# Weight quantisation divided between the scalar and vector engines, with warm-up matmuls added on the tensor engine

A Trainium2 kernel in raw Bass, reviewed for correctness before it was run.

## The reference

~~~python
import numpy as np
import jax
import jax.numpy as jnp
def _softmax(x, axis=-1):
    return jax.nn.softmax(x, axis=axis)
def _gelu(x):
    return jax.nn.gelu(x, approximate=True)
def _silu(x):
    return jax.nn.silu(x)
def _sigmoid(x):
    return jax.nn.sigmoid(x)
def _layernorm(x, axis=-1, eps=1e-05):
    m = jnp.mean(x, axis=axis, keepdims=True)
    v = jnp.var(x, axis=axis, keepdims=True)
    return (x - m) / jnp.sqrt(v + eps)
def _scatter_add(tgt, idx, src, axis=0):
    return tgt.at[idx].add(src)
def _segment_sum(src, seg, n):
    return jax.ops.segment_sum(src, seg, n)
kernel_name = 'mk_adj_preln_d2_adj_r2_5a0926'
def setup_inputs(seed: int=0):
    np.random.seed(seed)
    _w = jnp.asarray
    def _rec_inputs():
        import jax
        import jax.numpy as jnp
        _gk = jax.random.key(seed)
        x = 0.5 + 0.2887 * jax.random.normal(jax.random.fold_in(_gk, 1), (2048, 512), jnp.float32)
        _a = jax.random.bernoulli(jax.random.fold_in(_gk, 2), 0.00390625, (2048, 2048))
        _a = jnp.logical_or(_a, jnp.eye(2048, dtype=bool))
        _af = _a.astype(jnp.float32)
        _af = _af * jax.random.uniform(jax.random.fold_in(_gk, 3), (2048, 2048), jnp.float32, 0.05, 1)
        adj = _af
        return (x, adj)
    x, adj = _rec_inputs()
    def _L0_gnn_setup():
        import jax, jax.numpy as jnp
        import numpy as np
        NBITS = 4
        N_NODES = 4096
        IN_F = 512
        OUT_F = 512
        def _act_quant(x, alpha, b):
            n = float(2 ** b - 1)
            xd = x / alpha
            xc = jnp.minimum(xd, 1.0)
            xq = jnp.round(xc * n) / n
            return xq * alpha
        def _weight_quant(w, alpha, b):
            n = float(2 ** b - 1)
            wd = w / alpha
            wc = jnp.clip(wd, -1.0, 1.0)
            wq = jnp.round(jnp.abs(wc) * n) / n * jnp.sign(wc)
            return wq * alpha
        key = jax.random.key(seed)
        k1, k2, k3 = jax.random.split(key, 3)
        stdv = 1.0 / np.sqrt(OUT_F)
        inp = {'input': jax.random.uniform(k1, (N_NODES, IN_F), dtype=jnp.float32), 'adj': jax.random.uniform(k2, (N_NODES, N_NODES), dtype=jnp.float32), 'adj_scaling_factor': jnp.float32(2.0), 'weight': jax.random.uniform(k3, (IN_F, OUT_F), minval=-stdv, maxval=stdv, dtype=jnp.float32), 'wgt_alpha': jnp.float32(3.0), 'act_alpha': jnp.float32(1.0), 'act_alpha2': jnp.float32(1.0)}
        return inp
    _L0_gnn_all = _L0_gnn_setup()
    _L0_gnn_in = {k: v for k, v in _L0_gnn_all.items() if k in ('adj_scaling_factor', 'weight', 'wgt_alpha', 'act_alpha', 'act_alpha2')}
    del _L0_gnn_all
    def _L1_gnn_setup():
        import jax, jax.numpy as jnp
        import numpy as np
        N = 4096
        D = 512
        def adjacent_mat(adj):
            adj = adj + jnp.eye(adj.shape[0], dtype=adj.dtype)
            deg = jnp.sum(adj, axis=1)
            dinv = jnp.where(deg > 0, deg ** (-0.5), 0.0).astype(adj.dtype)
            return dinv[:, None] * adj * dinv[None, :]
        key = jax.random.key(seed)
        k1, k2 = jax.random.split(key)
        x = jax.random.normal(k1, (N, D), dtype=jnp.float32)
        Coefficient2 = 1e-08 * jnp.ones((N, N), dtype=jnp.float32)
        A = jax.random.uniform(k2, (N, N), dtype=jnp.float32)
        return {'x': x, 'Coefficient2': Coefficient2, 'A': A}
    _L1_gnn_all = _L1_gnn_setup()
    _L1_gnn_in = {k: v for k, v in _L1_gnn_all.items() if k in ()}
    del _L1_gnn_all
    return {'x': x, 'adj': adj, 'L0_gnn_adj_scaling_factor': _L0_gnn_in['adj_scaling_factor'], 'L0_gnn_weight': _L0_gnn_in['weight'], 'L0_gnn_wgt_alpha': _L0_gnn_in['wgt_alpha'], 'L0_gnn_act_alpha': _L0_gnn_in['act_alpha'], 'L0_gnn_act_alpha2': _L0_gnn_in['act_alpha2']}
def reference(x, adj, L0_gnn_adj_scaling_factor, L0_gnn_weight, L0_gnn_wgt_alpha, L0_gnn_act_alpha, L0_gnn_act_alpha2):
    import jax
    import jax.numpy as jnp
    def _L0_gnn_ref(input, adj, adj_scaling_factor, weight, wgt_alpha, act_alpha, act_alpha2):
        import jax, jax.numpy as jnp
        import numpy as np
        NBITS = 4
        N_NODES = 4096
        IN_F = 512
        OUT_F = 512
        def _act_quant(x, alpha, b):
            n = float(2 ** b - 1)
            xd = x / alpha
            xc = jnp.minimum(xd, 1.0)
            xq = jnp.round(xc * n) / n
            return xq * alpha
        def _weight_quant(w, alpha, b):
            n = float(2 ** b - 1)
            wd = w / alpha
            wc = jnp.clip(wd, -1.0, 1.0)
            wq = jnp.round(jnp.abs(wc) * n) / n * jnp.sign(wc)
            return wq * alpha
        bit = NBITS
        wb = bit - 1
        mean = jax.lax.stop_gradient(jnp.mean(weight))
        std = jax.lax.stop_gradient(jnp.std(weight, ddof=1))
        w_norm = (weight - mean) / std
        weight_q = _weight_quant(w_norm, wgt_alpha, wb)
        x = _act_quant(input, act_alpha, bit)
        wgt_delta = wgt_alpha / (2 ** (bit - 1) - 1)
        act_delta = act_alpha / (2 ** bit - 1)
        support = jnp.matmul(x / act_delta, weight_q / wgt_delta)
        support = support * act_delta * wgt_delta
        support = jax.nn.relu(support)
        support_q = _act_quant(support, act_alpha2, bit)
        support_delta = act_alpha2 / (2 ** bit - 1)
        output = jnp.matmul(adj / adj_scaling_factor, support_q / support_delta)
        return output * adj_scaling_factor * support_delta
    def _L1_gnn_ref(x, Coefficient2, A):
        import jax, jax.numpy as jnp
        import numpy as np
        N = 4096
        D = 512
        def adjacent_mat(adj):
            adj = adj + jnp.eye(adj.shape[0], dtype=adj.dtype)
            deg = jnp.sum(adj, axis=1)
            dinv = jnp.where(deg > 0, deg ** (-0.5), 0.0).astype(adj.dtype)
            return dinv[:, None] * adj * dinv[None, :]
        A_c = jax.lax.stop_gradient(A)
        adj = adjacent_mat((A_c + A_c.T) * 0.5)
        y = Coefficient2 @ adj
        y = y @ x
        return y
    h = jnp.maximum(_layernorm(x, axis=-1), 0.0)
    x = x + _L0_gnn_ref(h, adj, L0_gnn_adj_scaling_factor, L0_gnn_weight, L0_gnn_wgt_alpha, L0_gnn_act_alpha, L0_gnn_act_alpha2)
    h = jnp.maximum(_layernorm(x, axis=-1), 0.0)
    x = x + _L1_gnn_ref(h, adj, adj)
    return x
_drawn_inputs = setup_inputs
def setup_inputs(seed=0):
    import zlib
    import numpy as np
    out = dict(_drawn_inputs(seed))
    spreads = {}
    factors = {}
    for name, (base, spread) in spreads.items():
        noise = np.random.default_rng([zlib.crc32(name.encode()), seed]).standard_normal(out[name].shape)
        drawn = base * np.exp(spread * noise) if base else spread * noise
        out[name] = jnp.asarray(drawn.astype(out[name].dtype))
    for name, factor in factors.items():
        out[name] = (out[name] * factor).astype(out[name].dtype)
    return out
~~~

## The kernel before

This version passed the check below.

~~~python
from contextlib import ExitStack
import concourse.bass as bass
from concourse import mybir
F32 = mybir.dt.float32
F32R = mybir.dt.float32r
BF16 = mybir.dt.bfloat16
ALU = mybir.AluOpType
ACT = mybir.ActivationFunctionType
AX_X = mybir.AxisListType.X
P = 128
ACT_LEVELS = 15.0
WGT_LEVELS = 7.0
MAGIC = 1.5 * 2.0 ** 23
TINY = 2.0 ** -126
EPS = 1e-5
RING = 4
CHUNKS = [(0, 6), (6, 5), (11, 5), (0, 8), (8, 8), (0, 8), (8, 8)]
LAYER = [1, 1, 1, 2, 2, 3, 3]
BANKS = 8
def quantised_gnn_block(nc, x, adj, adj_t, weight, scalars, out):
    N, D = x.shape
    T = N // P
    KC = D // P
    QT = T // 4
    WIDE = max(n for _, n in CHUNKS) * P
    tiles_before = [sum(n for _, n in CHUNKS[:c]) for c in range(len(CHUNKS))]
    x_rows = x.rearrange("(t p) d -> t p d", p=P)
    out_rows = out.rearrange("(t p) d -> t p d", p=P)
    adj_rows = adj.rearrange("(t p) i -> t p i", p=P)
    adj_t_rows = adj_t.rearrange("(t p) i -> t p i", p=P)
    with ExitStack() as ctx:
        def sb(name, shape, dt=F32):
            return ctx.enter_context(nc.sbuf_tensor(name, shape, dt))
        def sem(name):
            return ctx.enter_context(nc.semaphore(name))
        x_sb = sb("x_sb", [P, T, D])
        moving = sb("moving", [P, 3 * T // 2, 2, D], F32R)
        stage_t = sb("stage_t", [P, RING, WIDE])
        stage_a = sb("stage_a", [P, RING, WIDE])
        w_hi = sb("w_hi", [P, 2, WIDE], F32R)
        w_lo = sb("w_lo", [P, 2, WIDE], F32R)
        wgt = sb("wgt", [P, KC, D])
        wgt_q = sb("wgt_q", [P, KC, D], BF16)
        y0 = sb("y0", [P, 2, D])
        z_full = y0
        xq = sb("xq", [P, 2, D], BF16)
        xq_t = sb("xq_t", [P, 2, KC, P], BF16)
        sup = sb("sup", [P, 2, D])
        ident = sb("ident", [P, P], BF16)
        two_i = sb("two_i", [P, 3, P])
        mean_w = sb("mean_w", [P, P])
        par = sb("par", [P, 4])
        rec = sb("rec", [P, 4])
        cst = sb("cst", [P, 8])
        wst = sb("wst", [P, KC, 6])
        wmv = sb("wmv", [P, 8])
        bn0 = sb("bn0", [P, RING, 6])
        mv0 = sb("mv0", [P, RING, 2])
        rstd0 = sb("rstd0", [P, RING])
        bias0 = sb("bias0", [P, RING])
        eps_col = sb("eps_col", [P, 1])
        zero_col = sb("zero_col", [P, 1])
        mean_rstd0 = sb("mean_rstd0", [P, RING])
        eps0 = sb("eps0", [P, RING])
        eps1 = sb("eps1", [P, 2])
        minus_half = sb("minus_half", [P, T])
        bn1 = sb("bn1", [P, 2, 6])
        mv1 = sb("mv1", [P, 2, 2])
        mean1 = sb("mean1", [P, T])
        rstd1 = sb("rstd1", [P, T])
        parts = sb("parts", [P, 6, T])
        deg_sum = sb("deg_sum", [P, T])
        deg = sb("deg", [P, T])
        deg_safe = sb("deg_safe", [P, T])
        root = sb("root", [P, T])
        mask = sb("mask", [P, T])
        dinv = sb("dinv", [P, T])
        half_dinv = sb("half_dinv", [P, T])
        z_scale = sb("z_scale", [P, T])
        z_bias = sb("z_bias", [P, T])
        bank = ctx.enter_context(nc.psum_tensor("bank", [P, BANKS, D], F32))
        turned = bank[:, 6, :].bitcast(BF16)
        support = bank[:, 7, :]
        x_loaded = [sem(f"x_loaded{i}") for i in range(RING)]
        t_loaded = [sem(f"t_loaded{i}") for i in range(RING)]
        a_loaded = [sem(f"a_loaded{i}") for i in range(RING)]
        wgt_loaded = [sem(f"wgt_loaded{i}") for i in range(KC)]
        par_loaded, stored, stored_odd = sem("par_loaded"), sem("stored"), sem("stored_odd")
        ident_zero, ident_ready, ones_ready, columns_ready, cst_done = (
            sem(s) for s in ("ident_zero", "ident_ready", "ones_ready", "columns_ready", "cst_done"))
        wgt_stat, wgt_avg, wgt_rstd, wgt_done = (sem(s) for s in ("wgt_stat", "wgt_avg", "wgt_rstd", "wgt_done"))
        aggregates = sem("aggregates")
        bn0_done, mv0_done, eps0_done, rstd0_done, prod0_done, norm0_ready = (
            sem(s) for s in ("bn0_done", "mv0_done", "eps0_done", "rstd0_done", "prod0_done", "norm0_ready"))
        y_ready, y_clipped, xq_ready = sem("y_ready"), sem("y_clipped"), sem("xq_ready")
        turned_ready, xq_t_ready, support_done, sup_ready, sup_clipped, q_ready = (
            sem(s) for s in ("turned_ready", "xq_t_ready", "support_done", "sup_ready", "sup_clipped", "q_ready"))
        hi_ready, lo_ready, weights_used = sem("hi_ready"), sem("lo_ready"), sem("weights_used")
        rows_summed = sem("rows_summed")
        sym_added, sym_ready = sem("sym_added"), sem("sym_ready")
        tile_done, tile_read = sem("tile_done"), sem("tile_read")
        bn1_done, mv1_done, eps1_done, norm1_done = (sem(s) for s in ("bn1_done", "mv1_done", "eps1_done", "norm1_done"))
        deg_summed, deg_ready, deg_root, deg_done, halved = (
            sem(s) for s in ("deg_summed", "deg_ready", "deg_root", "deg_done", "halved"))
        z_scaled, scale_done = sem("z_scaled"), sem("scale_done")
        z_full_ready, z_hi_ready, z_ready, u_hi_ready = (
            sem(s) for s in ("z_full_ready", "z_hi_ready", "z_ready", "u_hi_ready"))
        block = ctx.enter_context(nc.Block())
        def ahead(n, j, by):
            return n + (j + by) // 4, (j + by) % 4
        def u_pair(k):
            return k
        def z_pair(k):
            return T // 2 + k
        q_all = moving[:, T:T + T // 2, :, :].rearrange("p a h d -> p (a h) d")
        def store(eng, t, signal):
            eng.wait_ge(tile_read, 2 * T + t + 1)
            eng.dma_start(out_rows[t], x_sb[:, t, :]).then_inc(signal, 16)
        @block.sync
        def _(sp):
            def load_x(n, j):
                if not isinstance(n, int) or n > 0:
                    sp.wait_ge(x_loaded[j], 16 * n)
                sp.dma_start(x_sb[:, 4 * n + j, :], x_rows[4 * n + j]).then_inc(x_loaded[j], 16)
            def load_step(c, n, j):
                first, tiles = CHUNKS[c]
                cols = slice(first * P, (first + tiles) * P)
                g = T * c + 4 * n + j
                if c > 0 or not isinstance(n, int) or n > 0:
                    sp.wait_ge(lo_ready, g - RING + 1)
                    if LAYER[c] == 1 or (c == 3 and isinstance(n, int)):
                        sp.wait_ge(rows_summed, g - RING + 1)
                sp.dma_start(stage_t[:, j, :tiles * P], adj_t_rows[4 * n + j][:, cols]).then_inc(t_loaded[j], 16)
                if LAYER[c] < 3:
                    sp.dma_start(stage_a[:, j, :tiles * P], adj_rows[4 * n + j][:, cols]).then_inc(a_loaded[j], 16)
            sp.dma_start(par[:], scalars).then_inc(par_loaded, 16)
            for i in range(KC):
                sp.dma_start(wgt[:, i, :], weight[i * P:(i + 1) * P, :]).then_inc(wgt_loaded[i], 16)
            for j in range(4):
                load_x(0, j)
            for j in range(4):
                load_step(0, 0, j)
                load_x(1, j)
            for j in range(4):
                load_x(2, j)
            load_x(3, 0)
            load_x(3, 1)
            load_step(0, 1, 0)
            load_x(3, 2)
            load_step(0, 1, 1)
            load_x(3, 3)
            load_step(0, 1, 2)
            load_step(0, 1, 3)
            with sp.Fori(2, QT) as n:
                for j in range(4):
                    load_step(0, n, j)
            for c in range(1, len(CHUNKS)):
                for j in range(4 if c == 3 else 0):
                    load_step(c, 0, j)
                with sp.Fori(1 if c == 3 else 0, QT) as n:
                    for j in range(4):
                        load_step(c, n, j)
            with sp.Fori(0, T // 2) as t:
                store(sp, t, stored)
            for t in range(T // 2, T, 2):
                store(sp, t, stored)
            sp.wait_ge(stored, 16 * (T // 2 + T // 4))
        @block.gpsimd
        def _(pool):
            nc.gpsimd.memset(mean_w[:], 1.0 / P).then_inc(ones_ready, 1)
            nc.gpsimd.memset(minus_half[:], -0.5).then_inc(columns_ready, 1)
            nc.gpsimd.memset(eps_col[:], EPS).then_inc(columns_ready, 1)
            nc.gpsimd.memset(zero_col[:], 0.0).then_inc(columns_ready, 1)
            nc.gpsimd.memset(ident[:], 0.0).then_inc(ident_zero, 1)
            nc.gpsimd.memset(two_i[:], 0.0).then_inc(ident_zero, 1)
            pool.wait_ge(ident_zero, 2)
            for diagonal, value in ((ident[:], 1.0), (two_i[:, 0, :], 2.0)):
                nc.gpsimd.affine_select(out=diagonal, in_=diagonal, compare_op=ALU.not_equal, fill=value, base=0,
                                        pattern=[[-1, P]], channel_multiplier=1).then_inc(ident_ready, 1)
            def norm_x(n, j):
                t = 4 * n + j
                pool.wait_ge(mv0_done, t + 1)
                if not isinstance(n, int) or n > 0:
                    pool.wait_ge(y_ready, t - RING + 1)
                nc.gpsimd.tensor_tensor(eps0[:, j:j + 1], mv0[:, j, 1:2], eps_col[:], ALU.add).then_inc(eps0_done, 1)
                pool.wait_ge(eps0_done, t + 1)
                nc.gpsimd.tensor_tensor(rstd0[:, j:j + 1], eps0[:, j:j + 1], minus_half[:, 0:1],
                                        ALU.pow).then_inc(rstd0_done, 1)
                pool.wait_ge(rstd0_done, t + 1)
                nc.gpsimd.tensor_tensor(mean_rstd0[:, j:j + 1], mv0[:, j, 0:1], rstd0[:, j:j + 1],
                                        ALU.mult).then_inc(prod0_done, 1)
                pool.wait_ge(prod0_done, t + 1)
                nc.gpsimd.tensor_tensor(bias0[:, j:j + 1], zero_col[:], mean_rstd0[:, j:j + 1],
                                        ALU.subtract).then_inc(norm0_ready, 1)
            def norm_x1(t, b):
                pool.wait_ge(mv1_done, t + 1)
                nc.gpsimd.tensor_copy(mean1[:, t:t + 1], mv1[:, b, 0:1]).then_inc(eps1_done, 1)
                nc.gpsimd.tensor_tensor(eps1[:, b:b + 1], mv1[:, b, 1:2], eps_col[:], ALU.add).then_inc(eps1_done, 1)
                pool.wait_ge(eps1_done, 2 * t + 2)
                nc.gpsimd.tensor_tensor(rstd1[:, t:t + 1], eps1[:, b:b + 1], minus_half[:, 0:1],
                                        ALU.pow).then_inc(norm1_done, 1)
            pool.wait_ge(columns_ready, 3)
            norm_x(0, 0)
            pool.wait_ge(wgt_stat, KC + 5)
            nc.gpsimd.tensor_tensor(wmv[:, 6:7], wmv[:, 5:6], minus_half[:, 0:1], ALU.pow).then_inc(wgt_rstd, 1)
            for j in range(1, 4):
                norm_x(0, j)
            with pool.Fori(1, QT) as n:
                for j in range(4):
                    norm_x(n, j)
            def root_degrees(b):
                pool.wait_ge(deg_ready, 2 * b + 2)
                nc.gpsimd.tensor_tensor(root[:, 4 * b:4 * b + 4], deg_safe[:, 4 * b:4 * b + 4], minus_half[:, 0:4],
                                        ALU.pow).then_inc(deg_root, 1)
            for t in range(8):
                norm_x1(t, t % 2)
            root_degrees(0)
            for t in range(8, 11):
                norm_x1(t, t % 2)
            for b in range(1, 4):
                root_degrees(b)
            for t in range(11, T):
                norm_x1(t, t % 2)
        @block.scalar
        def _(act):
            def normalise_x(n, j):
                t = 4 * n + j
                act.wait_ge(norm0_ready, t + 1)
                if not isinstance(n, int) or t >= 2:
                    act.wait_ge(xq_ready, t - 1)
                nc.scalar.activation(y0[:, j % 2, :], x_sb[:, t, :], ACT.Relu, scale=rstd0[:, j:j + 1],
                                     bias=bias0[:, j:j + 1]).then_inc(y_ready, 1)
            def copy_turned(n, j):
                t = 4 * n + j
                act.wait_ge(turned_ready, t + 1)
                if not isinstance(n, int) or t >= 2:
                    act.wait_ge(support_done, t - 1)
                nc.scalar.activation(xq_t[:, j % 2, :, :].rearrange("p c r -> p (c r)"), turned[:, 0:D],
                                     ACT.Copy).then_inc(xq_t_ready, 1)
            def relu_support(n, j):
                t = 4 * n + j
                act.wait_ge(support_done, t + 1)
                if not isinstance(n, int) or t >= 2:
                    act.wait_ge(q_ready, t - 1)
                nc.scalar.activation(sup[:, j % 2, :], support, ACT.Relu, scale=cst[:, 1:2]).then_inc(sup_ready, 1)
            def split_hi(c, n, j):
                tiles = CHUNKS[c][1]
                g = T * c + 4 * n + j
                if LAYER[c] == 2:
                    act.wait_ge(sym_ready, g - 3 * T + 1)
                else:
                    act.wait_ge(t_loaded[j], 16 * (QT * c + n + 1))
                if not isinstance(n, int) or n > 0 or j >= 2:
                    act.wait_ge(weights_used, (T - 1) * c + 4 * n + j - 1)
                elif c > 0 and j == 0:
                    act.wait_ge(weights_used, (T - 1) * c)
                elif c > 0:
                    act.wait_ge(tile_done, tiles_before[c])
                sums = {"accum_out": parts[:, c, bass.ds(4 * n + j, 1)]} if LAYER[c] == 1 else {}
                nc.scalar.activation(w_hi[:, j % 2, :tiles * P], stage_t[:, j, :tiles * P], ACT.Copy,
                                     **sums).then_inc(hi_ready, 1)
            def sum_rows(c, n, j):
                tiles = CHUNKS[c][1]
                act.wait_ge(a_loaded[j], 16 * (QT * c + n + 1))
                nc.scalar.activation(stage_a[:, j, :tiles * P], stage_a[:, j, :tiles * P], ACT.Copy,
                                     accum_out=parts[:, 3 + c, bass.ds(4 * n + j, 1)]).then_inc(rows_summed, 1)
            def full_z(n, j):
                t = 4 * n + j
                if not isinstance(n, int) or t >= 2:
                    act.wait_ge(z_ready, t - 1)
                nc.scalar.activation(z_full[:, j % 2, :], x_sb[:, t, :], ACT.Relu, scale=z_scale[:, bass.ds(t, 1)],
                                     bias=z_bias[:, bass.ds(t, 1)]).then_inc(z_full_ready, 1)
                act.wait_ge(z_full_ready, t + 1)
                nc.scalar.activation(moving[:, z_pair(t), 0, :], z_full[:, j % 2, :], ACT.Copy).then_inc(z_hi_ready, 1)
            def hi_u(t):
                act.wait_ge(tile_done, T + t + 1)
                nc.scalar.activation(moving[:, u_pair(t), 0, :], bank[:, t % BANKS, :], ACT.Copy,
                                     scale=half_dinv[:, t:t + 1]).then_inc(u_hi_ready, 1)
            def slot0(n, j):
                static = isinstance(n, int)
                s = 4 * n + j if static else None
                split_hi_here = not static or s + 1 < T
                if split_hi_here:
                    split_hi(0, *ahead(n, j, 1))
                    relu_support(*ahead(n, j, 1))
                if not static or s + 5 < T:
                    normalise_x(*ahead(n, j, 5))
                if split_hi_here:
                    sum_rows(0, *ahead(n, j, 1))
            normalise_x(0, 0)
            normalise_x(0, 1)
            copy_turned(0, 0)
            split_hi(0, 0, 0)
            split_hi(0, 0, 1)
            act.wait_ge(cst_done, 5)
            relu_support(0, 0)
            copy_turned(0, 1)
            normalise_x(0, 2)
            relu_support(0, 1)
            copy_turned(0, 2)
            normalise_x(0, 3)
            sum_rows(0, 0, 0)
            normalise_x(1, 0)
            sum_rows(0, 0, 1)
            normalise_x(1, 1)
            with act.Fori(0, 2) as n:
                for j in range(4):
                    slot0(*ahead(n, j, 1))
            for s in range(9, T):
                slot0(s // 4, s % 4)
            split_hi(1, 0, 0)
            split_hi(1, 0, 1)
            sum_rows(1, 0, 0)
            sum_rows(1, 0, 1)
            for j in range(2, 4):
                split_hi(1, 0, j)
                sum_rows(1, 0, j)
            with act.Fori(1, QT) as n:
                for j in range(4):
                    split_hi(1, n, j)
                    sum_rows(1, n, j)
            split_hi(2, 0, 0)
            split_hi(2, 0, 1)
            sum_rows(2, 0, 0)
            sum_rows(2, 0, 1)
            for j in range(2, 4):
                split_hi(2, 0, j)
                sum_rows(2, 0, j)
            with act.Fori(1, 2) as n:
                for j in range(4):
                    split_hi(2, n, j)
                    sum_rows(2, n, j)
            for k in range(8, T):
                split_hi(2, k // 4, k % 4)
                sum_rows(2, k // 4, k % 4)
                if k == 8:
                    act.wait_ge(z_scaled, 1)
                if k % 2 == 0:
                    full_z(0, k // 2 - 4)
            for k in range(T):
                split_hi(3, k // 4, k % 4)
                if k in (0, 4, 7):
                    act.wait_ge(z_scaled, {0: 2, 4: 3, 7: 4}[k])
                if k + 4 < T:
                    full_z(*ahead(0, k, 4))
            for c in range(4, 7):
                for j in range(4):
                    split_hi(c, 0, j)
                    if c < 6 and j == 0:
                        for t in range(8 * (c - 4), 8 * (c - 3)):
                            hi_u(t)
                with act.Fori(1, QT) as n:
                    for j in range(4):
                        split_hi(c, n, j)
            for t in range(T // 2 + 1, T, 2):
                store(act, t, stored_odd)
            act.wait_ge(stored_odd, 16 * T // 4)
        @block.vector
        def _(dve):
            def moments_x(n, j):
                dve.wait_ge(x_loaded[j], 16 * (n + 1))
                nc.vector.bn_stats(bn0[:, j, :], x_sb[:, 4 * n + j, :]).then_inc(bn0_done, 1)
            def aggregate_x(n, j):
                t = 4 * n + j
                if not isinstance(n, int) or n > 0:
                    dve.wait_ge(norm0_ready, t - RING + 1)
                dve.wait_ge(bn0_done, t + 1)
                dve.sem_inc(aggregates, 1)
                nc.vector.bn_aggr(mv0[:, j, :], bn0[:, j, :]).then_inc(mv0_done, 1)
            def stats_x(n, j):
                moments_x(n, j)
                aggregate_x(n, j)
            def clip_x(n, j):
                t = 4 * n + j
                dve.wait_ge(y_ready, t + 1)
                nc.vector.tensor_scalar(y0[:, j % 2, :], y0[:, j % 2, :], cst[:, 0:1], ACT_LEVELS, ALU.mult,
                                        ALU.min).then_inc(y_clipped, 1)
            def round_x(n, j):
                t = 4 * n + j
                if not isinstance(n, int) or t >= 2:
                    dve.wait_ge(turned_ready, t - 1)
                dve.wait_ge(y_clipped, t + 1)
                nc.vector.tensor_scalar(xq[:, j % 2, :], y0[:, j % 2, :], MAGIC, MAGIC, ALU.add,
                                        ALU.subtract).then_inc(xq_ready, 1)
            def clip_support(n, j):
                dve.wait_ge(sup_ready, 4 * n + j + 1)
                nc.vector.tensor_scalar(sup[:, j % 2, :], sup[:, j % 2, :], cst[:, 2:3], ACT_LEVELS, ALU.mult,
                                        ALU.min).then_inc(sup_clipped, 1)
            def round_support(n, j):
                t = 4 * n + j
                dve.wait_ge(sup_clipped, t + 1)
                nc.vector.tensor_scalar(q_all[:, t, :], sup[:, j % 2, :], MAGIC, MAGIC, ALU.add,
                                        ALU.subtract).then_inc(q_ready, 1)
            def quantise_x(n, j):
                clip_x(n, j)
                round_x(n, j)
            def quantise_support(n, j):
                clip_support(n, j)
                round_support(n, j)
            def copy_turned(n, j):
                t = 4 * n + j
                dve.wait_ge(turned_ready, t + 1)
                dve.wait_ge(support_done, t - 1)
                nc.vector.tensor_copy(xq_t[:, j % 2, :, :].rearrange("p c r -> p (c r)"),
                                      turned[:, 0:D]).then_inc(xq_t_ready, 1)
            def split_lo(c, n, j):
                cols = CHUNKS[c][1] * P
                dve.wait_ge(hi_ready, T * c + 4 * n + j + 1)
                nc.vector.tensor_tensor(w_lo[:, j % 2, :cols], stage_t[:, j, :cols], w_hi[:, j % 2, :cols].bitcast(F32),
                                        ALU.subtract).then_inc(lo_ready, 1)
            def symmetrise(c, n, j):
                k = 4 * n + j
                done = T * (c - 3) + k + 1
                dve.wait_ge(t_loaded[j], 16 * (QT * c + n + 1))
                dve.wait_ge(a_loaded[j], 16 * (QT * c + n + 1))
                nc.vector.tensor_tensor(stage_t[:, j, :], stage_t[:, j, :], stage_a[:, j, :],
                                        ALU.add).then_inc(sym_added, 1)
                dve.wait_ge(sym_added, done)
                block_at = bass.ds((4 * (n % 2) + j) * P, P)
                which = n // 2 if c == 3 else 1 - n // 2
                nc.vector.tensor_tensor(stage_t[:, j, block_at], stage_t[:, j, block_at], two_i[:, which, :],
                                        ALU.add).then_inc(sym_ready, 1)
            def add_x(t):
                dve.wait_ge(tile_done, t + 1)
                nc.vector.scalar_tensor_tensor(out=x_sb[:, t, :], in0=bank[:, t % BANKS, :], scalar=cst[:, 3:4],
                                               in1=x_sb[:, t, :], op0=ALU.mult, op1=ALU.add).then_inc(tile_read, 1)
            def stats_x1(t, b):
                dve.wait_ge(tile_read, t + 1)
                nc.vector.bn_stats(bn1[:, b, :], x_sb[:, t, :]).then_inc(bn1_done, 1)
                if not isinstance(t, int) or t >= 2:
                    dve.wait_ge(norm1_done, t - 1)
                dve.wait_ge(bn1_done, t + 1)
                dve.sem_inc(aggregates, 1)
                nc.vector.bn_aggr(mv1[:, b, :], bn1[:, b, :]).then_inc(mv1_done, 1)
            def scale_z(first, end, batch):
                dve.wait_ge(norm1_done, end)
                nc.vector.tensor_tensor(z_scale[:, first:end], rstd1[:, first:end], dinv[:, first:end],
                                        ALU.mult).then_inc(scale_done, 1)
                dve.wait_ge(scale_done, batch)
                nc.vector.scalar_tensor_tensor(out=z_bias[:, first:end], in0=mean1[:, first:end], scalar=-1.0,
                                               in1=z_scale[:, first:end], op0=ALU.mult,
                                               op1=ALU.mult).then_inc(z_scaled, 1)
            def split_z(n, j):
                t = 4 * n + j
                dve.wait_ge(z_hi_ready, t + 1)
                nc.vector.tensor_tensor(moving[:, z_pair(t), 1, :], z_full[:, j % 2, :],
                                        moving[:, z_pair(t), 0, :].bitcast(F32), ALU.subtract).then_inc(z_ready, 1)
            def lo_u(t):
                dve.wait_ge(u_hi_ready, t + 1)
                nc.vector.scalar_tensor_tensor(out=moving[:, u_pair(t), 1, :], in0=bank[:, t % BANKS, :],
                                               scalar=half_dinv[:, t:t + 1],
                                               in1=moving[:, u_pair(t), 0, :].bitcast(F32), op0=ALU.mult,
                                               op1=ALU.subtract).then_inc(tile_read, 1)
            def add_x1(t):
                dve.wait_ge(tile_done, 2 * T + t + 1)
                nc.vector.tensor_tensor(x_sb[:, t, :], bank[:, t % BANKS, :], x_sb[:, t, :],
                                        ALU.add).then_inc(tile_read, 1)
            dve.wait_ge(par_loaded, 16)
            nc.vector.reciprocal(rec[:], par[:]).then_inc(cst_done, 1)
            dve.wait_ge(cst_done, 1)
            nc.vector.tensor_scalar(cst[:, 0:1], rec[:, 2:3], ACT_LEVELS, None, ALU.mult).then_inc(cst_done, 1)
            nc.vector.tensor_scalar(cst[:, 1:2], par[:, 2:3], par[:, 1:2], 1.0 / (ACT_LEVELS * WGT_LEVELS), ALU.mult,
                                    ALU.mult).then_inc(cst_done, 1)
            nc.vector.tensor_scalar(cst[:, 2:3], rec[:, 3:4], ACT_LEVELS, None, ALU.mult).then_inc(cst_done, 1)
            nc.vector.tensor_scalar(cst[:, 4:5], rec[:, 1:2], WGT_LEVELS, None, ALU.mult).then_inc(cst_done, 1)
            nc.vector.tensor_scalar(cst[:, 5:6], rec[:, 0:1], par[:, 0:1], par[:, 3:4], ALU.mult,
                                    ALU.mult).then_inc(cst_done, 1)
            dve.wait_ge(cst_done, 6)
            nc.vector.tensor_scalar(cst[:, 3:4], cst[:, 5:6], 1.0 / ACT_LEVELS, None, ALU.mult).then_inc(cst_done, 1)
            for i in range(KC):
                dve.wait_ge(wgt_loaded[i], 16)
                nc.vector.bn_stats(wst[:, i, :], wgt[:, i, :]).then_inc(wgt_stat, 1)
            dve.wait_ge(wgt_stat, KC)
            nc.vector.bn_aggr(wmv[:, 0:2], wst[:]).then_inc(wgt_stat, 1)
            stats_x(0, 0)
            dve.wait_ge(wgt_avg, 1)
            nc.vector.tensor_copy(wmv[:, 2:3], bank[:, 0, 0:1]).then_inc(wgt_stat, 1)
            dve.wait_ge(wgt_stat, KC + 2)
            nc.vector.tensor_tensor(wmv[:, 3:4], wmv[:, 0:1], wmv[:, 2:3], ALU.subtract).then_inc(wgt_stat, 1)
            dve.wait_ge(wgt_stat, KC + 3)
            nc.vector.scalar_tensor_tensor(out=wmv[:, 4:5], in0=wmv[:, 3:4], scalar=wmv[:, 3:4], in1=wmv[:, 1:2],
                                           op0=ALU.mult, op1=ALU.add).then_inc(wgt_stat, 1)
            stats_x(0, 1)
            dve.wait_ge(wgt_avg, 2)
            nc.vector.tensor_scalar(wmv[:, 5:6], bank[:, 1, 0:1], D * D / (D * D - 1.0), None,
                                    ALU.mult).then_inc(wgt_stat, 1)
            quantise_x(0, 0)
            dve.wait_ge(wgt_rstd, 1)
            nc.vector.tensor_tensor(wmv[:, 7:8], wmv[:, 6:7], cst[:, 4:5], ALU.mult).then_inc(wgt_stat, 1)
            dve.wait_ge(wgt_stat, KC + 6)
            nc.vector.tensor_scalar(wgt[:], wgt[:], wmv[:, 2:3], wmv[:, 7:8], ALU.subtract,
                                    ALU.mult).then_inc(wgt_done, 1)
            dve.wait_ge(wgt_done, 1)
            nc.vector.tensor_scalar(wgt[:], wgt[:], MAGIC, MAGIC + WGT_LEVELS, ALU.add, ALU.min).then_inc(wgt_done, 1)
            dve.wait_ge(wgt_done, 2)
            nc.vector.tensor_scalar(wgt_q[:], wgt[:], MAGIC - WGT_LEVELS, MAGIC, ALU.max,
                                    ALU.subtract).then_inc(wgt_done, 1)
            def slot0(n, j):
                static = isinstance(n, int)
                s = 4 * n + j if static else None
                if not static or s + 1 < T:
                    split_lo(0, *ahead(n, j, 1))
                if not static or s + 2 < T:
                    copy_turned(*ahead(n, j, 2))
                if not static or s + 1 < T:
                    clip_support(*ahead(n, j, 1))
                if not static or s + 6 < T:
                    moments_x(*ahead(n, j, 6))
                if not static or s + 1 < T:
                    round_support(*ahead(n, j, 1))
                if not static or s + 4 < T:
                    clip_x(*ahead(n, j, 4))
                if not static or s + 6 < T:
                    aggregate_x(*ahead(n, j, 6))
                if not static or s + 4 < T:
                    round_x(*ahead(n, j, 4))
            quantise_x(0, 1)
            stats_x(0, 2)
            split_lo(0, 0, 0)
            quantise_support(0, 0)
            stats_x(0, 3)
            quantise_x(0, 2)
            stats_x(1, 0)
            quantise_support(0, 1)
            split_lo(0, 0, 1)
            quantise_x(0, 3)
            stats_x(1, 1)
            stats_x(1, 2)
            quantise_x(1, 0)
            with dve.Fori(0, 2) as n:
                for j in range(4):
                    slot0(*ahead(n, j, 1))
            for s in range(9, T):
                slot0(s // 4, s % 4)
            split_lo(1, 0, 0)
            for t in range(0, 3):
                add_x(t)
            split_lo(1, 0, 1)
            for t in range(3, 5):
                add_x(t)
            split_lo(1, 0, 2)
            add_x(5)
            split_lo(1, 0, 3)
            for j in range(4):
                split_lo(1, 1, j)
                if j % 2:
                    stats_x1(j // 2, j // 2)
            with dve.Fori(2, QT) as n:
                for j in range(4):
                    split_lo(1, n, j)
                    if j % 2:
                        stats_x1(2 * n - 2 + j // 2, j // 2)
            def degrees(b):
                at = slice(4 * b, 4 * b + 4)
                dve.wait_ge(hi_ready, 2 * T + 4 * b + 4)
                dve.wait_ge(rows_summed, 2 * T + 4 * b + 4)
                nc.vector.tensor_reduce(deg_sum[:, at], parts[:, :, at].rearrange("p s t -> p t s"), AX_X,
                                        ALU.add).then_inc(deg_summed, 1)
                dve.wait_ge(deg_summed, 2 * b + 1)
                nc.vector.tensor_scalar(deg[:, at], deg_sum[:, at], 0.5, 1.0, ALU.mult, ALU.add).then_inc(deg_summed, 1)
                dve.wait_ge(deg_summed, 2 * b + 2)
                nc.vector.tensor_scalar(mask[:, at], deg[:, at], 0.0, None, ALU.is_gt).then_inc(deg_ready, 1)
                nc.vector.tensor_scalar(deg_safe[:, at], deg[:, at], TINY, None, ALU.max).then_inc(deg_ready, 1)
            def inverse_roots(b):
                at = slice(4 * b, 4 * b + 4)
                dve.wait_ge(deg_root, b + 1)
                nc.vector.tensor_tensor(dinv[:, at], root[:, at], mask[:, at], ALU.mult).then_inc(deg_done, 1)
                dve.wait_ge(deg_done, b + 1)
                nc.vector.tensor_scalar(half_dinv[:, at], dinv[:, at], 0.5, None, ALU.mult).then_inc(halved, 1)
            split_lo(2, 0, 0)
            for t in range(6, 8):
                add_x(t)
            split_lo(2, 0, 1)
            for t in range(8, 11):
                add_x(t)
            beside = {2: [(stats_x1, 6, 0)], 3: [(stats_x1, 7, 1)],
                      4: [(degrees, 0), (stats_x1, 8, 0)],
                      5: [(inverse_roots, 0), (scale_z, 0, 4, 1)],
                      6: [(stats_x1, 9, 1)], 7: [(stats_x1, 10, 0)],
                      8: [(degrees, 1)],
                      9: [(inverse_roots, 1), (scale_z, 4, 8, 2), (split_z, 0, 0)],
                      10: [], 11: [(split_z, 0, 1)],
                      12: [(degrees, 2)],
                      13: [(inverse_roots, 2), (scale_z, 8, 11, 3), (split_z, 0, 2)],
                      14: [(symmetrise, 3, 0, 0)],
                      15: [(split_z, 0, 3)]}
            for k in range(2, T):
                split_lo(2, k // 4, k % 4)
                for work, *args in beside[k]:
                    work(*args)
            beside = {0: [(symmetrise, 3, 0, 1)] + [(add_x, t) for t in range(11, T)],
                      1: [(split_z, 1, 0), (symmetrise, 3, 0, 2), (stats_x1, 11, 1)],
                      2: [(split_z, 1, 1), (symmetrise, 3, 0, 3), (stats_x1, 12, 0), (degrees, 3)],
                      3: [(split_z, 1, 2), (symmetrise, 3, 1, 0), (stats_x1, 13, 1), (inverse_roots, 3)],
                      4: [(split_z, 1, 3), (symmetrise, 3, 1, 1), (stats_x1, 14, 0)],
                      5: [(split_z, 2, 0), (symmetrise, 3, 1, 2), (stats_x1, 15, 1)],
                      6: [(split_z, 2, 1), (symmetrise, 3, 1, 3), (scale_z, 11, T, 4)]}
            for k in range(T):
                split_lo(3, k // 4, k % 4)
                if k in beside:
                    for work, *args in beside[k]:
                        work(*args)
                else:
                    if k < T - 1:
                        symmetrise(3, *ahead(0, k, 1))
                    if k + 3 < T:
                        split_z(*ahead(0, k, 3))
                    if k >= T - 2:
                        symmetrise(4, 0, k - T + 2)
            for j in range(4):
                split_lo(4, 0, j)
                if j == 0:
                    for t in range(0, 8):
                        lo_u(t)
                symmetrise(4, *ahead(0, j, 2))
            with dve.Fori(1, QT - 1) as n:
                for j in range(4):
                    split_lo(4, n, j)
                    symmetrise(4, *ahead(n, j, 2))
            for j in range(4):
                split_lo(4, QT - 1, j)
                if j < 2:
                    symmetrise(4, QT - 1, j + 2)
            for c, finish in ((5, lo_u), (6, add_x1)):
                for j in range(4):
                    split_lo(c, 0, j)
                    if j == 0:
                        for t in range(8, T) if c == 5 else range(0, 8):
                            finish(t)
                with dve.Fori(1, QT) as n:
                    for j in range(4):
                        split_lo(c, n, j)
            for t in range(8, T):
                add_x1(t)
        @block.tensor
        def _(pe):
            def transpose_x(n, j):
                t = 4 * n + j
                pe.wait_ge(xq_ready, t + 1)
                if not isinstance(n, int) or t >= 1:
                    pe.wait_ge(xq_t_ready, t)
                for i in range(KC):
                    last = nc.tensor.transpose(turned[:, i * P:(i + 1) * P], xq[:, j % 2, i * P:(i + 1) * P], ident[:])
                last.then_inc(turned_ready, 1)
            def support_product(n, j):
                t = 4 * n + j
                pe.wait_ge(xq_t_ready, t + 1)
                if not isinstance(n, int) or t >= 1:
                    pe.wait_ge(sup_ready, t)
                for i in range(KC):
                    last = nc.tensor.matmul(support, xq_t[:, j % 2, i, :], wgt_q[:, i, :], start=(i == 0),
                                            stop=(i == KC - 1))
                last.then_inc(support_done, 1)
            def step(c, k, parity, first=False, last=False):
                start_tile, tiles = CHUNKS[c]
                layer = LAYER[c]
                pe.wait_ge(lo_ready, T * c + k + 1)
                if c == 0:
                    pe.wait_ge(q_ready, k + 1)
                if c == 3:
                    pe.wait_ge(z_ready, k + 1)
                if c == 5:
                    pe.wait_ge(tile_read, T + k + 1)
                hi, lo = w_hi[:, parity], w_lo[:, parity]
                if layer == 1:
                    passes = [(hi, q_all[:, k, :]), (lo, q_all[:, k, :])]
                else:
                    pair = z_pair(k) if layer == 2 else u_pair(k)
                    passes = [(hi, moving[:, pair, 0, :]), (hi, moving[:, pair, 1, :]), (lo, moving[:, pair, 0, :])]
                for i in range(tiles):
                    t = start_tile + i
                    order = T * (layer - 1) + t
                    if first and order >= BANKS:
                        pe.wait_ge(tile_read, order - BANKS + 1)
                    for m, (w, mov) in enumerate(passes):
                        mm = nc.tensor.matmul(bank[:, t % BANKS, :], w[:, i * P:(i + 1) * P], mov,
                                              start=(first and m == 0), stop=(last and m == len(passes) - 1))
                    if last:
                        mm.then_inc(tile_done, 1)
                if not last:
                    mm.then_inc(weights_used, 1)
            pe.wait_ge(ones_ready, 1)
            for i, column in ((0, 0), (1, 4)):
                pe.wait_ge(wgt_stat, (KC + 1, KC + 4)[i])
                nc.tensor.matmul(bank[:, i, 0:1], mean_w[:], wmv[:, column:column + 1], start=True,
                                 stop=True).then_inc(wgt_avg, 1)
            pe.wait_ge(ident_ready, 1)
            transpose_x(0, 0)
            pe.wait_ge(wgt_done, 3)
            support_product(0, 0)
            transpose_x(0, 1)
            def slot0(n, j, last=False):
                static = isinstance(n, int)
                s = 4 * n + j if static else None
                step(0, 4 * n + j, j % 2, last=last)
                if not static or s + 2 < T:
                    support_product(*ahead(n, j, 2))
                if not static or s + 3 < T:
                    transpose_x(*ahead(n, j, 3))
            support_product(0, 1)
            transpose_x(0, 2)
            step(0, 0, 0, first=True)
            support_product(0, 2)
            transpose_x(0, 3)
            with pe.Fori(0, 3) as n:
                for j in range(4):
                    slot0(*ahead(n, j, 1))
            for s in range(13, T):
                slot0(s // 4, s % 4, last=(s == T - 1))
            for c in range(1, len(CHUNKS)):
                step(c, 0, 0, first=True)
                step(c, 1, 1)
                with pe.Fori(1, T // 2 - 1) as m:
                    for j in range(2):
                        step(c, 2 * m + j, j)
                step(c, T - 2, 0)
                step(c, T - 1, 1, last=True)
def kernel(x, adj, L0_gnn_adj_scaling_factor, L0_gnn_weight, L0_gnn_wgt_alpha, L0_gnn_act_alpha, L0_gnn_act_alpha2):
    import numpy as np
    import concourse.bacc as bacc
    from concourse.bass_utils import run_bass_kernel_spmd
    adj = np.asarray(adj)
    scalars = [np.asarray(s).reshape(1) for s in (L0_gnn_adj_scaling_factor, L0_gnn_wgt_alpha, L0_gnn_act_alpha,
                                                  L0_gnn_act_alpha2)]
    arrays = {
        "x": np.ascontiguousarray(x),
        "adj": np.ascontiguousarray(adj),
        "adj_t": np.ascontiguousarray(adj.T),
        "weight": np.ascontiguousarray(L0_gnn_weight),
        "scalars": np.ascontiguousarray(np.broadcast_to(np.concatenate(scalars)[None, :], (P, len(scalars)))),
    }
    nc = bacc.Bacc("TRN2", target_bir_lowering=False, num_devices=1)
    args = [nc.dram_tensor(f"in_{name}", a.shape, F32, kind="ExternalInput").ap() for name, a in arrays.items()]
    out = nc.dram_tensor("out", arrays["x"].shape, F32, kind="ExternalOutput").ap()
    quantised_gnn_block(nc, *args, out)
    result = run_bass_kernel_spmd(nc, [{f"in_{name}": a for name, a in arrays.items()}], core_ids=[0])
    return result.results[0]["out"]
~~~

## The change

The change shortens the start of the kernel by dividing the 4×512-column weight quantisation in two. The scalar engine centres the first half and takes the rounding constant off it, while the vector engine handles the other half and the scaling and clipping of both. The negated mean is stored so that both engines can centre with an add, and the first activation tile is quantised after the weight clip. Two throwaway matmuls on the first `x` tile keep the tensor engine busy before the first transposes.

~~~diff
--- before.py
+++ after.py
@@ -16,13 +16,15 @@
 RING = 4
 CHUNKS = [(0, 6), (6, 5), (11, 5), (0, 8), (8, 8), (0, 8), (8, 8)]
 LAYER = [1, 1, 1, 2, 2, 3, 3]
 BANKS = 8
+WARM_UP = 2
 def quantised_gnn_block(nc, x, adj, adj_t, weight, scalars, out):
     N, D = x.shape
     T = N // P
     KC = D // P
     QT = T // 4
+    HALF = KC // 2
     WIDE = max(n for _, n in CHUNKS) * P
     tiles_before = [sum(n for _, n in CHUNKS[:c]) for c in range(len(CHUNKS))]
     x_rows = x.rearrange("(t p) d -> t p d", p=P)
     out_rows = out.rearrange("(t p) d -> t p d", p=P)
@@ -87,9 +89,12 @@
         wgt_loaded = [sem(f"wgt_loaded{i}") for i in range(KC)]
         par_loaded, stored, stored_odd = sem("par_loaded"), sem("stored"), sem("stored_odd")
         ident_zero, ident_ready, ones_ready, columns_ready, cst_done = (
             sem(s) for s in ("ident_zero", "ident_ready", "ones_ready", "columns_ready", "cst_done"))
-        wgt_stat, wgt_avg, wgt_rstd, wgt_done = (sem(s) for s in ("wgt_stat", "wgt_avg", "wgt_rstd", "wgt_done"))
+        wgt_stat, wgt_avg, wgt_rstd = sem("wgt_stat"), sem("wgt_avg"), sem("wgt_rstd")
+        wgt_centred, wgt_centred_act, wgt_scaled, wgt_clipped, wgt_done, wgt_done_act = (
+            sem(s) for s in ("wgt_centred", "wgt_centred_act", "wgt_scaled", "wgt_clipped", "wgt_done",
+                             "wgt_done_act"))
         aggregates = sem("aggregates")
         bn0_done, mv0_done, eps0_done, rstd0_done, prod0_done, norm0_ready = (
             sem(s) for s in ("bn0_done", "mv0_done", "eps0_done", "rstd0_done", "prod0_done", "norm0_ready"))
         y_ready, y_clipped, xq_ready = sem("y_ready"), sem("y_clipped"), sem("xq_ready")
@@ -286,10 +291,15 @@
                 if not static or s + 5 < T:
                     normalise_x(*ahead(n, j, 5))
                 if split_hi_here:
                     sum_rows(0, *ahead(n, j, 1))
+            act.wait_ge(wgt_stat, KC + 2)
+            nc.scalar.activation(wgt[:, :HALF, :], wgt[:, :HALF, :], ACT.Identity,
+                                 bias=wmv[:, 2:3]).then_inc(wgt_centred_act, 1)
             normalise_x(0, 0)
             normalise_x(0, 1)
+            act.wait_ge(wgt_clipped, 1)
+            nc.scalar.activation(wgt_q[:, :HALF, :], wgt[:, :HALF, :], ACT.Copy, bias=-MAGIC).then_inc(wgt_done_act, 1)
             copy_turned(0, 0)
             split_hi(0, 0, 0)
             split_hi(0, 0, 1)
             act.wait_ge(cst_done, 5)
@@ -473,28 +483,36 @@
             dve.wait_ge(wgt_stat, KC)
             nc.vector.bn_aggr(wmv[:, 0:2], wst[:]).then_inc(wgt_stat, 1)
             stats_x(0, 0)
             dve.wait_ge(wgt_avg, 1)
-            nc.vector.tensor_copy(wmv[:, 2:3], bank[:, 0, 0:1]).then_inc(wgt_stat, 1)
+            nc.vector.tensor_scalar(wmv[:, 2:3], bank[:, 0, 0:1], -1.0, None, ALU.mult).then_inc(wgt_stat, 1)
             dve.wait_ge(wgt_stat, KC + 2)
-            nc.vector.tensor_tensor(wmv[:, 3:4], wmv[:, 0:1], wmv[:, 2:3], ALU.subtract).then_inc(wgt_stat, 1)
+            nc.vector.tensor_tensor(wmv[:, 3:4], wmv[:, 0:1], wmv[:, 2:3], ALU.add).then_inc(wgt_stat, 1)
             dve.wait_ge(wgt_stat, KC + 3)
             nc.vector.scalar_tensor_tensor(out=wmv[:, 4:5], in0=wmv[:, 3:4], scalar=wmv[:, 3:4], in1=wmv[:, 1:2],
                                            op0=ALU.mult, op1=ALU.add).then_inc(wgt_stat, 1)
             stats_x(0, 1)
             dve.wait_ge(wgt_avg, 2)
             nc.vector.tensor_scalar(wmv[:, 5:6], bank[:, 1, 0:1], D * D / (D * D - 1.0), None,
                                     ALU.mult).then_inc(wgt_stat, 1)
-            quantise_x(0, 0)
+            nc.vector.tensor_scalar(wgt[:, HALF:, :], wgt[:, HALF:, :], wmv[:, 2:3], None,
+                                    ALU.add).then_inc(wgt_centred, 1)
             dve.wait_ge(wgt_rstd, 1)
             nc.vector.tensor_tensor(wmv[:, 7:8], wmv[:, 6:7], cst[:, 4:5], ALU.mult).then_inc(wgt_stat, 1)
             dve.wait_ge(wgt_stat, KC + 6)
-            nc.vector.tensor_scalar(wgt[:], wgt[:], wmv[:, 2:3], wmv[:, 7:8], ALU.subtract,
-                                    ALU.mult).then_inc(wgt_done, 1)
-            dve.wait_ge(wgt_done, 1)
-            nc.vector.tensor_scalar(wgt[:], wgt[:], MAGIC, MAGIC + WGT_LEVELS, ALU.add, ALU.min).then_inc(wgt_done, 1)
-            dve.wait_ge(wgt_done, 2)
-            nc.vector.tensor_scalar(wgt_q[:], wgt[:], MAGIC - WGT_LEVELS, MAGIC, ALU.max,
+            dve.wait_ge(wgt_centred_act, 1)
+            nc.vector.tensor_scalar(wgt[:, :HALF, :], wgt[:, :HALF, :], wmv[:, 7:8], MAGIC, ALU.mult,
+                                    ALU.add).then_inc(wgt_scaled, 1)
+            dve.wait_ge(wgt_centred, 1)
+            nc.vector.tensor_scalar(wgt[:, HALF:, :], wgt[:, HALF:, :], wmv[:, 7:8], MAGIC, ALU.mult,
+                                    ALU.add).then_inc(wgt_scaled, 1)
+            for i, part in enumerate((slice(0, HALF), slice(HALF, KC))):
+                dve.wait_ge(wgt_scaled, i + 1)
+                nc.vector.tensor_scalar(wgt[:, part, :], wgt[:, part, :], MAGIC + WGT_LEVELS, MAGIC - WGT_LEVELS,
+                                        ALU.min, ALU.max).then_inc(wgt_clipped, 1)
+            quantise_x(0, 0)
+            dve.wait_ge(wgt_clipped, 2)
+            nc.vector.tensor_scalar(wgt_q[:, HALF:, :], wgt[:, HALF:, :], MAGIC, None,
                                     ALU.subtract).then_inc(wgt_done, 1)
             def slot0(n, j):
                 static = isinstance(n, int)
                 s = 4 * n + j if static else None
@@ -683,11 +701,15 @@
             for i, column in ((0, 0), (1, 4)):
                 pe.wait_ge(wgt_stat, (KC + 1, KC + 4)[i])
                 nc.tensor.matmul(bank[:, i, 0:1], mean_w[:], wmv[:, column:column + 1], start=True,
                                  stop=True).then_inc(wgt_avg, 1)
+            pe.wait_ge(x_loaded[0], 16)
+            for i in range(WARM_UP):
+                nc.tensor.matmul(bank[:, i + 2, :], mean_w[:], x_sb[:, 0, :], start=True, stop=True)
             pe.wait_ge(ident_ready, 1)
             transpose_x(0, 0)
-            pe.wait_ge(wgt_done, 3)
+            pe.wait_ge(wgt_done, 1)
+            pe.wait_ge(wgt_done_act, 1)
             support_product(0, 0)
             transpose_x(0, 1)
             def slot0(n, j, last=False):
                 static = isinstance(n, int)
~~~

## The check

The check is the build for the chip, then a run in the instruction-level simulator with its race detector on. The run must end, and the outputs must be finite and agree with the reference within bounds. The ways it can end:

A. it passes
B. a data race: two accesses to the same memory (SBUF, PSUM or DRAM) that nothing orders, a PSUM bank conflict among them
C. a semaphore race: a wait that different increments can meet, or an increment or clear that is not ordered with a wait and can change what the wait sees
D. deadlock or hang: instructions wait on each other for ever, whether the build finds the cycle, the simulator stops, or the run times out
E. NaN or inf turns up in an output or on the way
F. wrong values: finite, but they differ from the reference by more than the check allows
G. a read of memory that was never written or still holds another tile's data, or an access out of bounds
H. the build refuses the kernel: no space, an operand or instruction that the hardware rules do not allow, or a check of the builder such as low-precision accumulation
I. the chip stops the program with an error

## The review, before the run

**Deadlock at start-up.** The new cross-engine waits are the main risk, so each engine is traced in turn.
- DVE reaches `wgt_stat` = KC+2 = 6 with only PE's first `wgt_avg`, which needs KC+1 = 5.
- ACT's first instruction waits for 6 and then raises `wgt_centred_act`.
- DVE goes on to KC+4 = 8. PE gives the second `wgt_avg`, and DVE reaches KC+5 = 9.
- Pool has finished `norm_x(0, 0)`, which needs `mv0_done` 1. It sees 9 and raises `wgt_rstd`.
- DVE writes `wmv[:, 7:8]` (count 10 = KC+6), waits for `wgt_centred_act`, scales and clips.
- ACT waits for `wgt_clipped` only after `normalise_x(0, 0)` and `(0, 1)`. These need `norm0_ready` 1 and 2, and Pool can give both because `stats_x(0, 1)` comes earlier on DVE.
- DVE's moved `quantise_x(0, 0)` needs `y_ready` 1, which ACT issues before it blocks.
- PE needs `xq_ready` 1, `wgt_done` 1, `wgt_done_act` 1 and `xq_t_ready` 1. All are reachable, and there is no cycle.

**`wgt`, first half.**
- The DMA write reaches ACT through DVE's `wgt_loaded[i]` waits and `act.wait_ge(wgt_stat, KC + 2)`. That wait also puts the `bn_stats` reads before ACT's in-place write.
- DVE scales after `wgt_centred_act` and clips after `wgt_scaled` 1.
- ACT reads after `wgt_clipped` 1. Part 0 is clipped first and both increments come from DVE in order, so the value 1 can only mean part 0.

**`wgt`, second half.** It stays on DVE, with a wait at each step: `wgt_centred` 1, `wgt_scaled` 2, `wgt_clipped` 2.

**`wgt_q`.** The two writers touch disjoint halves, and PE waits for one increment from each. The old threshold of 3 on `wgt_done` is gone and now reads 1, which matches its single increment.

**`wmv`.** Column 2 now holds the negated mean. All consumers changed with it: column 3 uses `ALU.add`, both centring operations add, and no subtract of column 2 remains. ACT reads column 2 while DVE writes columns 3 to 5, which are disjoint bytes.

**Warm-up matmuls.**
- They write banks 2 and 3 while DVE may still read bank 1, so no bank is shared.
- Each is a closed group (`start=True, stop=True`) of 512 fp32 columns, one full bank.
- The next writer is `step(0, 0, 0, first=True)` on PE itself, also with `start`.
- `mean_w` is covered by `ones_ready`.
- `x_sb[:, 0, :]` is covered by `x_loaded[0]` ≥ 16. SP issues the next DMA on that semaphore only after 16, so two DMAs cannot fill that count together.
- The later overwrite of `x_sb[:, 0, :]` in `add_x(0)` waits for `tile_done`, which a later PE matmul raises. In-order PE completion covers the unsignalled warm-up read, as it already covers the unsignalled transposes.

**Numerics.**
- `ACT.Identity` with scale 1 and bias −mean is one fp32 rounding, equal to DVE's add.
- Scaling then adding MAGIC keeps the old rounding order.
- MAGIC ± 7 are exact integers in fp32. Clipping before removing MAGIC gives integers in −7..7, exact in bf16.
- `tensor_scalar(..., -1.0, None, ALU.mult)` is exact.

**Operand rules.**
- The Trainium skill (ScalarE: Activation LUTs) allows bias as an immediate or as a per-partition pointer, and both forms appear here.
- Mixed pointer and immediate scalars in `tensor_scalar` were already used in `clip_x`.
- An fp32 matmul with `mean_w` was already used.
- Five more semaphores leave the total below the 256 on the core, of which some are reserved.

**Least trusted place.** `ACT.Copy, bias=-MAGIC` is the first Copy with a nonzero bias in this file. If the builder refused it, the build would fail. If the bias were ignored, `wgt_q` would hold about 1.26e7. The documented `func(scale * in + bias)` closes this, and using Identity where the bias is a tensor looks like the correct split.

Chances: A 91, B 2, C 1, D 1, E 0.5, F 2, G 0.5, H 2, I 0.

Forecast: A.

## The result

The version passed the check.

## Which parts matter

Each of these was run through the same check:

- the change without its part at lines 477 to 479 (from `nc.vector.tensor_copy(wmv[:, 2:3], bank[:, 0, 0:1]).then_inc(wgt_stat,`) of the kernel before: gave wrong values ("output 0 (2048, 512): relative error 7.754e-02 (under 2e-2 is asked for); farthest at (1828, 409): 17.092357635498047 for 22.991989135742188")
- the change without its part at lines 491 to 689 (from `nc.vector.tensor_scalar(wgt[:], wgt[:], wmv[:, 2:3], wmv[:, 7:8], ALU.`) of the kernel before: failed with a data race ("RaceCondition: Single-core race (core 0) / READ(wgt) without proper synchronization with prior op WRITE(wgt) which is Activation instruction #1, but this READ is only synchronized with Activation instructions through #0. / Prior Instruction I-746 : ACT Activation wait:S[wgt_stat]>=6 out=[dt.float32@wgt_set:[[2048, 128], [1, 1024]]] in=[dt.float32@wgt_set:[[2048, 128], [1, 1024]], dt.float32@wmv_set+2:[[8, 128], [1, 1]], 1, 0] func=ActivationFunctionType.Identity  update:S[wgt_centred_act]++1")

## Why

**The sign of the mean.** Column 2 of `wmv` now holds the negated mean, from `nc.vector.tensor_scalar(wmv[:, 2:3], bank[:, 0, 0:1], -1.0, None, ALU.mult)`. Its three users changed with it. Column 3 takes `ALU.add`, ACT centres with `bias=wmv[:, 2:3]`, and DVE centres the second half with `ALU.add`. The run with lines 477 to 479 put back decides this. By the code, column 3 then subtracts a positive mean and stays right, while both centrings add the mean instead of removing it. That run gave a relative error of 7.754e-02 against a bound of 2e-2.

**First half of `wgt`.** ACT centres it after `act.wait_ge(wgt_stat, KC + 2)`, which is 6. DVE alone raises that semaphore: four `bn_stats`, then `bn_aggr` at 5, then column 2 at 6. So 6 covers the weight loads, the statistics reads and the bias column.

DVE scales this half after `dve.wait_ge(wgt_centred_act, 1)`. The run without the part at lines 491 to 689, which includes that wait, stopped with a race. A READ of `wgt` was not ordered after ACT's Identity WRITE. The message does not name the reader; by the code, the old whole-tile DVE operation fits.

**Back to ACT, and on to PE.** The clip loop does part 0 first, so `act.wait_ge(wgt_clipped, 1)` can only mean the first half. With the parts in the other order, ACT could read an unclipped half (not run). The two writers of `wgt_q` fill disjoint halves. PE waits for each with `pe.wait_ge(wgt_done, 1)` and `pe.wait_ge(wgt_done_act, 1)`. Leaving out the second wait might have changed nothing here: `support_product(0, 0)` also waits for `xq_t_ready` 1, which ACT raises in `copy_turned(0, 0)`, after the `wgt_q` write in its own queue (not run).

**No cycle.**
- ACT stands in order at the Identity, `normalise_x(0, 0)`, `normalise_x(0, 1)`, then the wait for `wgt_clipped`.
- DVE stands in order at column 2, the remaining statistics, the wait for `wgt_centred_act`, both clips, then `quantise_x(0, 0)`.
- ACT needs only 6 to raise `wgt_centred_act`, which DVE gives before it waits.
- Pool does `norm_x(0, 0)`, then waits for 9 (KC+5). DVE reaches 9 without ACT. `norm_x(0, 1)` follows, so both normalisations can finish.
- `y_ready` is raised before ACT blocks on the clip.

**Warm-up matmuls.** They write banks 2 and 3 through `bank[:, i + 2, :]`. DVE may still be reading the variance from bank 1 then. Indexing with plain `i` would have put them on banks 0 and 1, which DVE reads (not run). `pe.wait_ge(x_loaded[0], 16)` covers the load of `x_sb[:, 0, :]`. SP starts the next load on that semaphore only after 16, so no other DMA can help to meet the wait. `step(0, 0, 0, first=True)` later starts fresh groups in those banks. `add_x(0)` overwrites the `x` tile only after `tile_done`, which a later matmul on PE raises.

**Numerics.** The product is formed before `MAGIC` is added, so rounding happens at the same place as before. `MAGIC` ± 7 is exact in fp32. Clipping before the constant is taken off leaves integers from −7 to 7, exact in bf16, whether DVE subtracts `MAGIC` or ACT uses `bias=-MAGIC`.

**Not settled.** No run removes the warm-up matmuls, the `x_loaded[0]` wait or the `wgt_done_act` wait alone. The second part bundles many edits, so its race does not test each new wait. Whether the start became faster is not shown.

## On a chip

The pass leaves open whether the chip's toolchain treats `ACT.Copy` with a bias of `-MAGIC` as the simulator did. The Trainium skill (ScalarE activation tables) says that Copy gets its own operand handling in the compiler back end but does not say what that means for a bias, so no chip run shown settles it.

## The review in hindsight

The forecast was right. Two steps decided it: the count of `wgt_stat` through 5, 6, 8, 9 and 10 against the waits of PE, ACT, Pool and DVE, and the check that "All consumers changed with it" for the negated mean. The runs with parts left out bear on the second step and on the hand-over of `wgt`, not on the count: the old sign gives wrong values, and removing the DVE side of the hand-over gives a race on `wgt`.

One closing step was weaker than it sounds. The bias on `ACT.Copy` was closed with the general formula `func(scale * in + bias)`, though the skill's activation-table page says that Copy has operand handling of its own. The pass closes the point for the simulator.

## What to carry to other kernels

When in-place work on one buffer is divided between engines, list every hand-over and find one wait for each, and check that the awaited count can only mean the part that is read. In the run without the DVE part, which held the wait on `wgt_centred_act`, the race detector objected. When a stored value changes sign, follow every reader of that column: here the old sign still ran to the end and was caught only by comparison with the reference.
